# A change to a kernel

A Trainium2 kernel in raw Bass. Each change is traced through the code before it is run; then its result is given, and at the end why.

## The inputs

The reference program's inputs, by name, type and shape:

~~~text
x: float32 [6250, 256]
src: int32 [200000]
dst: int32 [200000]
L0_gnn_W: float32 [3, 256, 256]
L0_gnn_al: float32 [3, 8, 32]
L0_gnn_ar: float32 [3, 8, 32]
L0_gnn_b: float32 [3, 256]
L0_mix_Wq: float32 [256, 256]
L0_mix_Wkv: float32 [512, 256]
L0_mix_Wproj: float32 [256, 256]
L0_mix_bproj: float32 [256]
L0_ffn_gamma: float32 [256]
L0_ffn_beta: float32 [256]
L0_ffn_Wr: float32 [256, 8]
L0_ffn_br: float32 [8]
L0_ffn_W1: float32 [8, 256, 512]
L0_ffn_b1: float32 [8, 512]
L0_ffn_W2: float32 [8, 512, 256]
L0_ffn_b2: float32 [8, 256]
~~~

## The kernel

This version passes the check below. Parts that the changes do not touch are left out, as marked.

~~~python
import numpy as np
import concourse.bass as bass
from concourse import mybir
from contextlib import ExitStack
F32 = mybir.dt.float32
BF16 = mybir.dt.bfloat16
I32 = mybir.dt.int32
U32 = mybir.dt.uint32
U16 = mybir.dt.uint16
ALU = mybir.AluOpType
ACT = mybir.ActivationFunctionType
AX = mybir.AxisListType
P = 128
N = 6250
E = 200000
C = 256
H = 8
D = C // H
LAYERS = 3
NT = -(-N // P)
# ... lines 21 to 28 stand in the diff
CELL = 64
SHIFT = (SLOT // CELL).bit_length() - 1
CELLS = 32
EP = CELLS * CELL * P
NO_NODE = 65535
BIG = 4096
EXT = C + 3 * H
MSG = H * (D + 1)
ROW = MSG + 2 * H
UV = 2 * H
PARTS = 3
# ... lines 40 to 45 stand in the diff
R_LOGIT, R_MAX, R_INDEX, R_D, R_T, R_W12, R_W = 0, 8, 16, 24, 28, 32, 40
SAFE = 60.0
LOW = -1e30
K_ID, K_IOTA, K_BASE, K_VALID, K_CELL, K_CINV, K_TRI, K_LAST, K_MASK, K_ONE, K_NODE = (
    0, P, 2 * P, 2 * P + NT + 1, 2 * P + 2 * NT + 1, 2 * P + 2 * NT + 1 + CELLS, 2 * P + 2 * NT + 1 + 2 * CELLS,
    2 * P + 3 * NT + 1 + 2 * CELLS, 2 * P + 3 * NT + 2 + 2 * CELLS, 3 * P + 3 * NT + 2 + 2 * CELLS,
    4 * P + 3 * NT + 2 + 2 * CELLS)
K_PREV = K_NODE + NT + 1
K_NEXT = K_PREV + NT
K_ALL = K_NEXT + NT
def constants():
    k = np.zeros((P, K_ALL), np.float32)
    p = np.arange(P)[:, None]
    k[:, K_ID:K_IOTA] = np.eye(P)
    k[:, K_IOTA:K_BASE] = np.arange(P)
    k[:, K_BASE:K_VALID] = P * np.arange(NT + 1)
    k[:, K_VALID:K_CELL] = p + P * np.arange(NT) < N
    cell = p * CELLS + np.arange(CELLS)
# ... lines 64 to 73 left out
def build(nc, a, out):
    es = ExitStack()
    with es:
        def sb(name, shape, dt=F32):
            return es.enter_context(nc.sbuf_tensor(name, shape, dt))
        def sem(name):
            return es.enter_context(nc.semaphore(name))
        table = [nc.dram_tensor(f"table{l}", (NP, ROW), F32).ap() for l in range(LAYERS)]
        xnT_d = nc.dram_tensor("xnT_d", (NT, P, C), F32).ap()
        qT_d = nc.dram_tensor("qT_d", (NT, P, C), F32).ap()
        ctl_d = nc.dram_tensor("ctl_d", (NT, CTL), I32).ap()
        dst16_d = nc.dram_tensor("dst16_d", (EP,), U16).ap()
        kc = sb("kc", [P, K_ALL])
        ident, iota = kc[:, K_ID:K_IOTA], kc[:, K_IOTA:K_BASE]
        ones = kc[:, K_ONE:K_ONE + P]
        node = kc[:, K_NODE:K_PREV]
        base, valid = kc[:, K_BASE:K_VALID], kc[:, K_VALID:K_CELL]
        res = sb("res", [P, NT, C])
        wext = sb("wext", [P, LAYERS, 2, EXT])
        b_bc = sb("b_bc", [P, LAYERS, C])
        bproj = sb("bproj", [P, C])
# ... lines 95 to 101 stand in the diff
        wr = sb("wr", [P, 2, EXPERTS])
        gb = sb("gb", [P, 4])
        br = sb("br", [P, EXPERTS])
        eler = sb("eler", [P, NT, 3 * H])
        uv = sb("uv", [P, NT, UV])
        uvb = sb("uvb", [P, NT + 1, PARTS, UV], BF16)
# ... lines 108 to 114 stand in the diff
        lg2 = sb("lg2", [P, CH, UV])
        lg = sb("lg", [P, CH, H])
        ex = sb("ex", [P, CH, H])
        msg = sb("msg", [P, CH, MSG])
        zb = sb("zb", [P, MSG], BF16)
        ctl = sb("ctl", [1, NT, CTL], I32)
        small = sb("small", [P, 256])
        ismall = sb("ismall", [P, 64], I32)
        mv = sb("mv", [P, NT, 2])
        bst = sb("bst", [P, 7, 6])
        bag = sb("bag", [P, 7, 2])
        rstd = sb("rstd", [P, NT])
        deviate = sb("deviate", [P, 1])[:]
        warm = sb("warm", [P, 2])
        xn = sb("xn", [P, 2, C])
        xT = sb("xT", [P, 2, 2, P])
        hrow = sb("hrow", [P, 2, ROW])
        rec = sb("rec", [P, H])
        region = sb("region", [P, 3584])
        dcell = region[:, 0:CELLS * CELL].bitcast(I32).rearrange("p (a b) -> p a b", b=CELL)
# ... lines 135 to 141 stand in the diff
        neg = region[:, 256:768]
        epos = region[:, 768:1280]
        kq = region[:, 1280:1792]
        vx = region[:, 1792:1792 + C + 1]
        ctxm = region[:, 2060:2316].rearrange("p (b n) -> p b n", b=2)
        ksx = region[:, 2316:2572].rearrange("p (b n) -> p b n", b=2)
        qTs = region[:, 2572:2828].rearrange("p (b n) -> p b n", b=2)
        den = region[:, 2828:3084]
        ats = region[:, 3084:3340]
        gT = region[:, 0:1024].rearrange("p (s b n) -> p s b n", s=2, b=HB)
        yacc = region[:, 1024:1536].rearrange("p (s c) -> p s c", s=2)
        rt = region[:, 1536:1600]
        wT = region[0:EXPERTS, 1700:1828]
        mi8 = region[:, 1830:1838].bitcast(U32)
        def by_head(x):
            return x.rearrange("p (h d) -> p h d", h=H)
        bank = [es.enter_context(nc.psum_tensor(f"bank{i}", [P, 512], F32)) for i in range(8)]
        acc = bank[0]
        uv_p = bank[2]
        y_psum = (bank[1], bank[7])
        q_psum = bank[1][:, 0:C]
        tp = hp = bank[3]
# ... lines 164 to 170 stand in the diff
        ctl_out, ctl_in, zeros_ready = sem("ctl_out"), sem("ctl_in"), sem("zeros_ready")
        ranges_ready, prev_ready, d16_ready, d16_out = map(sem, ("ranges_ready", "prev_ready", "d16_ready", "d16_out"))
# ... lines 173 to 179 stand in the diff
                "meta_in", "dst_in", "meta_ready", "gathered",
                "selT_ready", "uv_ready", "logit_ready", "ex_ready", "msg_ready",
                "agg_done", "acc_done", "acc_free"))
        xo_ready, xoT_psum, xoT_ready = (
            [sem(f"{n}{l}") for l in range(LAYERS - 1)] for n in ("xo_ready", "xoT_psum", "xoT_ready"))
        seg_free, seg_meta, seg_rows, seg_max, seg_turned = (
# ... lines 186 to 193 stand in the diff
        qT_in, at_psum, ats_ready, o_psum, o_free = map(sem, ("qT_in", "at_psum", "ats_ready", "o_psum", "o_free"))
        f_var, f_std = sem("f_var"), sem("f_std")
        f_xn, f_tp, f_xT, f_lg, f_d, f_t, f_w, f_wT_p, f_wT, f_h, f_g, f_y, f_yd, f_acc = map(
            sem, ("f_xn", "f_tp", "f_xT", "f_lg", "f_d", "f_t", "f_w", "f_wT_p", "f_wT", "f_h", "f_g",
# ... lines 198 to 205 stand in the diff
            _, values = nc.values_load_multi_w_load_instructions(row, engines=[eng.engine], min_val=0, max_val=TOTAL_MAX)
            return values
        def tile_loads(eng, T):
            row = ctl[0:1, bass.ds(T, 1), 0:5].rearrange("a b c -> a (b c)")
            _, values = nc.values_load_multi_w_load_instructions(row, engines=[eng.engine], min_val=0, max_val=EP - SLOT)
            return values
        def ring_rounds(eng):
            return eng.value_load(ctl[0:1, 0:1, 8:9].rearrange("a b c -> a (b c)"), min_val=NT // LISTS, max_val=TOTAL_MAX // LISTS)
        def exact_asked(eng, l):
# ... lines 215 to 221 stand in the diff
            sp.dma_start(dcell, a["dst"].rearrange("(p a b) -> p a b", p=P, b=CELL)).then_inc(d_in, 16)
            sp.dma_start(kc[:], a["consts"]).then_inc(k_in, 16)
            sp.dma_start(res[:], a["x"].rearrange("(t p) c -> p t c", p=P)).then_inc(x_in, 16)
            for l in range(LAYERS):
                sp.dma_start(wext[:, l, :, 0:C], a["W"][l].rearrange("(k p) c -> p k c", p=P)).then_inc(w_in, 16)
            sp.dma_start(albc, a["al"].rearrange("(a l) c -> a l c", a=1).to_broadcast([P, LAYERS, C])).then_inc(w_in, 16)
            sp.dma_start(arbc, a["ar"].rearrange("(a l) c -> a l c", a=1).to_broadcast([P, LAYERS, C])).then_inc(w_in, 16)
            for dst, src in ((b_bc[:], a["b"].rearrange("(a l) c -> a l c", a=1).to_broadcast([P, LAYERS, C])),
                             (bproj[:], a["bproj"].rearrange("(a c) -> a c", a=1).to_broadcast([P, C])),
                             (br[:], a["br"].rearrange("(a c) -> a c", a=1).to_broadcast([P, EXPERTS])),
# ... lines 232 to 238 stand in the diff
                sp.dma_start(dst, src).then_inc(late_in, 16)
            sp.wait_ge(d16_ready, 1)
            sp.dma_start(dst16_d.rearrange("(p e) -> p e", p=P), d16).then_inc(d16_out, 16)
            sp.wait_ge(ctl_ready, 1)
            sp.dma_start(ctl_d, ismall[0:NT, 16:16 + CTL]).then_inc(ctl_out, 16)
            sp.wait_ge(ctl_out, 16)
            sp.dma_start(ctl[:], ctl_d.rearrange("(a t) c -> a t c", a=1)).then_inc(ctl_in, 16)
            def first_store(T, b):
                sp.wait_ge(xT_ready, T + 1)
                sp.dma_start(xnT_d[bass.ds(T, 1), :, :].rearrange("a p c -> (a p) c"),
                             xT[:, b, :, :].rearrange("p a b -> p (a b)")).then_inc(xT_out[b], 16)
                sp.wait_ge(hp_free[0], T + 3)
                sp.dma_start(table[0][bass.ds(T * P, P), :], hrow[:, b, :]).then_inc(row_out[0][b], 16)
            first_store(0, 0)
            with sp.Fori(0, NT // 2) as i:
                first_store(2 * i + 1, 1)
                first_store(2 * i + 2, 0)
            sp.wait_ge(ctl_in, 16)
            sp.wait_ge(d16_out, 16)
            for l in range(LAYERS):
                def edges_of(g, start, first):
                    return nc.s_assert_within(start + (g - first) * SLOT, 0, EP - SLOT,
                                              skip_runtime_bounds_check_because="a tile's slots end inside the padding")
                with sp.If(exact_asked(sp, l) > 0), sp.Fori(0, NT) as T:
                    start, _, last, shift, first = tile_loads(sp, T)
                    with sp.Fori(first, last + 1) as g:
                        sp.wait_ge(seg_free[l], g + shift)
                        sp.sem_inc(seg_taken, 1)
                        sp.dma_start(meta[:, 0, :, :].rearrange("p c w -> p (c w)"),
                                     a["edges"][bass.ds(2 * edges_of(g, start, first), SLOT * 2)].rearrange("(p f) -> p f", p=P)
                                     ).then_inc(seg_meta[l], 16)
                def load_list(g, start, first):
                    edge, r = edges_of(g, start, first), g % LISTS
                    sp.dma_start(meta[:, bass.ds(r, 1), :, :].rearrange("p a c w -> p (a c w)"),
                                 a["edges"][bass.ds(2 * edge, SLOT * 2)].rearrange("(p f) -> p f", p=P)).then_inc(meta_in[l], 16)
                    sp.dma_start(dstb[:, bass.ds(r, 1), :].rearrange("p a e -> p (a e)"),
                                 dst16_d[bass.ds(edge, SLOT)].rearrange("(a e) -> a e", a=1).to_broadcast([P, SLOT])
                                 ).then_inc(dst_in[l], 16)
                def last_landed(g):
                    landed = sp.snap(16 * g)
                    sp.wait_ge(meta_in[l], landed)
                    sp.wait_ge(dst_in[l], landed)
                    sp.sem_inc(slot_taken, 1)
                def announce_last(g, shift):
                    sp.wait_ge(msg_ready[l], g + shift)
                    sp.sem_inc(meta_ready[l], 1)
                def tile_lists(T):
# ... lines 286 to 296 stand in the diff
                with sp.Fori(1, NT) as T:
# ... lines 298 to 305 stand in the diff
            pool.memset(zb[:], 0.0).then_inc(zeros_ready, 1)
            pool.memset(hrow[:], 1.0).then_inc(zeros_ready, 1)
            pool.wait_ge(ctl_in, 16)
# ... lines 309 to 321 stand in the diff
                    last, shift, first, _, _, _ = tile_slots(pool, T)
                    with pool.Fori(first, last + 1) as g:
                        pool.wait_ge(seg_meta[l], 16 * (g + shift))
                        pool.sem_inc(seg_taken, 1)
                        for c in range(CH):
                            gather_row(0, 0, c, seg_rows[l])
                pool.wait_ge(meta_ready[l], 1)
                for c in range(CH):
# ... lines 330 to 343 stand in the diff
                act.wait_ge(row_out[l][b], 16 * turn)
                act.wait_ge(h_done[l], T + 1)
                act.activation(by_head(hrow[:, b, 0:MSG])[:, :, 0:D], psum[:, 0:C].rearrange("p (h d) -> p h d", h=H), ACT.Copy)
                act.activation(hrow[:, b, MSG:ROW], psum[:, C:C + UV], ACT.Copy)
                act.activation(eler[:, bass.ds(T, 1), :].rearrange("p a c -> p (a c)"), psum[:, C:EXT], ACT.Copy).then_inc(hp_free[l], 1)
            for b in range(2):
                act.sem_inc(row_out[0][b], 16)
                act.sem_inc(xT_out[b], 16)
            act.sem_inc(hp_free[0], 2)
            act.wait_ge(zeros_ready, 2)
            act.wait_ge(var_ready, 1)
            act.activation(rstd[:], rstd[:], ACT.Sqrt).then_inc(std_ready, 1)
            def first_copy(T, b, turn):
                act.wait_ge(xT_out[b], 16 * turn)
                act.wait_ge(xT_psum, T + 1)
                act.activation(xT[:, b, :, :].rearrange("p a b -> p (a b)"), first_tp[b][:, 0:C], ACT.Copy).then_inc(xT_ready, 1)
            first_copy(0, 0, 1)
# ... lines 361 to 371 left out
            def gelu(T, e):
                act.wait_ge(f_h, EXPERTS * T + e + 1)
# ... lines 374 to 385 left out
            def weights_copy(T):
                act.wait_ge(f_wT_p, T + 1)
                act.activation(wT, hp[0:EXPERTS, P:2 * P], ACT.Copy).then_inc(f_wT, 1)
            def store_tile(T):
                act.wait_ge(f_acc, T + 1)
                act.wait_ge(f_out, 16 * (T + 2))
                act.dma_start(out[bass.ds(T * P, P), :], yacc[:, bass.ds(T % 2, 1), :].rearrange("p a c -> p (a c)")
                              ).then_inc(f_out, 16)
            for l in range(LAYERS):
                if l + 1 < LAYERS:
                    act.sem_inc(row_out[l + 1][0], 16)
                    act.sem_inc(hp_free[l + 1], 1)
                if l == 0:
                    act.sem_inc(q_out, 16)
# ... lines 400 to 410 left out
                def next_rows(T):
                    row_copy(T, 0, l + 1, T + 1, hp)
                    act.drain()
                    act.dma_start(table[l + 1][bass.ds(T * P, P), :], hrow[:, 0, :]).then_inc(row_out[l + 1][0], 16)
                def pairs(T, after):
                    last, shift, first, end1, end2, _ = tile_slots(act, T)
                    n0, n1, n2, n3 = (act.snap(v + shift) for v in (first, end1, end2, last))
# ... lines 418 to 430 left out
                def tile(T, previous):
                    def after(part):
# ... lines 433 to 448 left out
                        if part == 4 and l == 0:
                            act.wait_ge(kq_ready, T + 1)
                            act.dma_start(qT_d[bass.ds(T, 1), :, :].rearrange("a p c -> (a p) c"), kq[:, C:2 * C]).then_inc(q_out, 16)
# ... lines 452 to 481 left out
                def load_input(T):
                    act.dma_start(xnTs.rearrange("p b n -> p (b n)"),
                                  xnT_d[bass.ds(T, 1), :, :].rearrange("a p c -> (a p) c")).then_inc(xnT_in, 16)
                def load_queries(T):
                    act.dma_start(qTs.rearrange("p b n -> p (b n)"),
                                  qT_d[bass.ds(T, 1), :, :].rearrange("a p c -> (a p) c")).then_inc(qT_in, 16)
                if l == 0:
                    act.activation(warm[:, 0:1], zb[:, 0:1], ACT.Copy)
                    act.drain()
                    act.activation(warm[:, 1:2], warm[:, 0:1], ACT.Exp)
                    load_input(0)
                if l == 1:
                    load_queries(0)
                if l + 1 < LAYERS:
                    tile(0, None)
                    with act.Fori(1, NT) as T:
                        tile(T, T - 1)
                    turned(NT - 1)
                    next_rows(NT - 1)
                    act.wait_ge(xnT_in if l == 0 else qT_in, 16 * (NT + 1))
                else:
# ... lines 503 to 508 stand in the diff
                    last_tile(2, 0, 1, None)
                    with act.Fori(3, NT) as T:
                        last_tile(T, T - 2, T - 1, T - 3)
                    for part in range(5):
                        experts(part, NT - 2, NT - 1, NT - 3, False)
                    for part in range(5):
                        experts(part, NT - 1, None, NT - 2, False)
                    store_tile(NT - 1)
                if l == 0:
                    act.wait_ge(q_out, 16 * (NT + 1))
        @block.vector
        def _(dve):
            dve_v = nc.vector
            dve.wait_ge(w_in, 16 * (LAYERS + 2))
            hv = hit[:, 0:LAYERS * 2 * C].rearrange("p (l k c) -> p l k c", l=LAYERS, k=2)
            hr = hit[:, 0:LAYERS * 2 * C].rearrange("p (l h d) -> p l h d", l=LAYERS * 2, h=H)
            wflat = wext[:, :, :, :].rearrange("p l k c -> p (l k) c")
            for src, at in ((albc, C), (arbc, C + UV)):
                for l in range(LAYERS):
# ... lines 528 to 532 left out
            def norm_stats(src, to):
                with dve.Fori(0, NT // 7) as i:
# ... lines 535 to 540 left out
                    dve_v.tensor_copy(to[:, bass.ds(7 * i, 7), :], bag[:])
                    dve.drain()
            def res_tile(T):
                return res[:, bass.ds(T, 1), :].rearrange("p a c -> p (a c)")
            dve.wait_ge(x_in, 16)
            dve.wait_ge(k_in, 16)
            norm_stats(lambda i, j: res_tile(7 * i + j), mv)
            dve_v.tensor_scalar(rstd[:], mv[:, :, 1], EPS, None, ALU.add).then_inc(var_ready, 1)
            dve.wait_ge(d_in, 16)
# ... lines 550 to 556 left out
            h1 = hit[:, 0:NC].rearrange("p (t c) -> p t c", t=NT)
            h2 = hit[:, NC:2 * NC].rearrange("p (t c) -> p t c", t=NT)
# ... lines 559 to 570 left out
            dve.sem_inc(flags_ready, 1)
# ... lines 572 to 583 left out
            dve_v.tensor_scalar(d16.rearrange("p (s c q) -> p s c q", c=CH, q=P),
                                dcell.rearrange("p a b -> p (a b)").rearrange("p (s q c) -> p s c q", c=CH, q=P),
# ... lines 586 to 593 left out
            low, high, end, held, rows, share, ring, last = (span[0:NT, at:at + 1] for at in range(8))
# ... lines 595 to 610 left out
            dve_v.tensor_tensor(ring, slots_before, share, ALU.subtract)
            dve_v.tensor_scalar(ismall[0:NT, 4:5], slots_all, -1.0, float(LISTS * TOTAL_MAX + 1), ALU.mult, ALU.add)
            dve_v.tensor_scalar(ismall[0:NT, 5:6], slots_all, float(LISTS - 2), None, ALU.add)
            dve.drain()
            dve_v.tensor_scalar(ismall[0:NT, 4:5], ismall[0:NT, 4:5], LISTS - 1, None, ALU.bitwise_and)
            dve_v.tensor_scalar(out_ctl[:, 8:9], ismall[0:NT, 5:6], LISTS.bit_length() - 1, None, ALU.logical_shift_right)
# ... lines 617 to 624 left out
            dve_v.tensor_tensor(last, ring, held, ALU.add)
# ... lines 626 to 629 left out
            dve_v.tensor_scalar(out_ctl[:, 0:1], low, float(SLOT), None, ALU.mult)
            dve_v.scalar_tensor_tensor(out_ctl[:, 1:2], ring, 1.0, share, ALU.add, ALU.add)
            dve_v.tensor_copy(out_ctl[:, 2:3], last)
            dve_v.tensor_tensor(out_ctl[:, 3:4], pairs_before, ring, ALU.subtract)
            dve_v.tensor_scalar(out_ctl[:, 4:5], ring, 1.0, None, ALU.add)
# ... lines 635 to 638 left out
            dve_v.tensor_scalar(ring, ring, 2.0, None, ALU.add)
            dve.drain()
            dve_v.tensor_tensor(ring, ring, third[:, 0:1], ALU.add)
            dve.drain()
            dve_v.tensor_tensor(third[:, 1:2], third[:, 1:2], ring, ALU.add)
            dve_v.tensor_copy(out_ctl[:, 5:6], ring)
# ... lines 645 to 649 left out
            def first(T, b):
                dve.wait_ge(xn_free, T + 1)
                dve_v.tensor_scalar(xn[:, b, :], res_tile(T), mv[:, bass.ds(T, 1), 0:1].rearrange("p a b -> p (a b)"),
                                    rstd[:, bass.ds(T, 1)], ALU.subtract, ALU.mult).then_inc(xn_ready, 1)
            first(0, 0)
            with dve.Fori(0, NT // 2) as i:
                first(2 * i + 1, 1)
                first(2 * i + 2, 0)
# ... lines 658 to 662 left out
            def largest_two(T):
                lgt, mx, i8 = (rt[:, at:at + 8] for at in (R_LOGIT, R_MAX, R_INDEX))
                dve.wait_ge(f_lg, T + 1)
                dve_v.tensor_tensor(lgt, hp[:, 0:EXPERTS], br[:], ALU.add)
# ... lines 667 to 673 left out
            def weights(T):
                i8, t, w12 = rt[:, R_INDEX:R_INDEX + 8], rt[:, R_T:R_T + 1], rt[:, R_W12:R_W12 + 2]
                wf, tmp = rt[:, R_W:R_W + EXPERTS], rt[:, R_LOGIT:R_LOGIT + EXPERTS]
# ... lines 677 to 680 left out
                dve_v.tensor_scalar(wf, iota[:, 0:EXPERTS], i8[:, 0:1], w12[:, 0:1], ALU.is_equal, ALU.mult)
                dve_v.tensor_scalar(tmp, iota[:, 0:EXPERTS], i8[:, 1:2], w12[:, 1:2], ALU.is_equal, ALU.mult)
# ... lines 683 to 685 left out
            def out_tile(T):
                return yacc[:, bass.ds(T % 2, 1), :].rearrange("p a c -> p (a c)")
            def gather_expert(T, e):
                dve.wait_ge(f_y, EXPERTS * T + e + 1)
# ... lines 690 to 694 left out
            def finish_tile(T):
                dve.wait_ge(f_y, EXPERTS * T + EXPERTS)
                dve_v.tensor_tensor(out_tile(T), out_tile(T), bias_p, ALU.add)
                dve.drain()
                gather_expert(T, EXPERTS - 1)
                dve.sem_inc(f_acc, 1)
# ... lines 701 to 713 left out
                    gather_expert(T, 3)
                    gather_expert(T, 4)
                if part == 4 and T is not None:
                    gather_expert(T, 5)
                    gather_expert(T, 6)
            def exact_maxima(l):
                dve.sem_inc(seg_free[l], 1)
                with dve.If(exact_asked(dve, l) > 0), dve.Fori(0, NT) as T:
                    last, shift, first, _, _, _ = tile_slots(dve, T)
                    dve_v.memset(seg, LOW)
                    with dve.Fori(first, last + 1) as g:
                        dve.wait_ge(seg_rows[l], 16 * CH * (g + shift))
                        dve_v.tensor_scalar(dl[:], meta[:, 0, :, 1:2].rearrange("p c w -> p (c w)"),
                                            base[:, bass.ds(T, 1)], None, ALU.subtract)
                        dve.drain()
                        for c in range(CH):
                            dve_v.tensor_scalar(sel[:, c, :], iota, dl[:, c:c + 1], LOW, ALU.not_equal, ALU.mult)
# ... lines 731 to 737 stand in the diff
                    dve.sem_inc(seg_max[l], 1)
                    dve.wait_ge(seg_turned[l], T + 1)
                    for b in range(2):
                        dve_v.tensor_reduce(small[:, 96 + b * H // 2:96 + (b + 1) * H // 2],
                                            bank[6 + b][:, :].rearrange("p (h e) -> p h e", h=H // 2), AX.X, ALU.max)
                    dve.drain()
                    dve_v.tensor_copy(uv[:, bass.ds(T, 1), 0:H].rearrange("p a h -> p (a h)"), small[:, 96:96 + H])
                    dve.drain()
            def reference_logits(l):
                ext = eler[:, :, :].rearrange("p t c -> p c t")
                dve_v.tensor_reduce(small[:, 0:H], ext[:, 0:H, :], AX.X, ALU.max)
                dve_v.tensor_reduce(small[:, H:2 * H], ext[:, 0:H, :], AX.X, ALU.min)
                dve.drain()
                dve_v.tensor_scalar(small[:, H:2 * H], small[:, H:2 * H], -1.0, None, ALU.mult)
                dve.drain()
                dve.sem_inc(extremes, 1)
                dve.wait_ge(extremesT, l + 1)
# ... lines 755 to 758 left out
                dve.sem_inc(spread, 1)
# ... lines 760 to 776 left out
                c = hit[:, 0:NT * H].rearrange("p (t h) -> p t h", h=H)
# ... lines 778 to 781 left out
                dve.drain()
                dve_v.tensor_tensor(v, v, c, ALU.subtract)
                dve.drain()
                flat = uv[:, :, :]
                rest = hit[:, 1024:1024 + NT * UV].rearrange("p (t c) -> p t c", c=UV)
                part = [uvb[:, 0:NT, i, :] for i in range(PARTS)]
                dve_v.tensor_copy(part[0], flat)
                dve.drain()
                dve_v.tensor_tensor(rest, flat, part[0], ALU.subtract)
                dve.drain()
                dve_v.tensor_copy(part[1], rest)
                dve.drain()
                dve_v.tensor_tensor(rest, rest, part[1], ALU.subtract)
                dve.drain()
                dve_v.tensor_copy(part[2], rest).then_inc(uvb_ready, 1)
            dve_v.memset(uvb[:, NT, :, :], 0.0)
            for l in range(LAYERS):
# ... lines 799 to 806 stand in the diff
                if l == 1:
                    dve.sem_inc(o_free, 1)
                if l == 0:
                    dve.wait_ge(late_in, 16 * LATE)
                    dve_v.tensor_tensor(b_bc[:, 2, :], b_bc[:, 2, :], bproj[:], ALU.add)
                def selectT(g, T, done):
# ... lines 813 to 821 stand in the diff
                    dve.drain()
                    dve.wait_ge(gathered[l], g)
                    dve_v.tensor_tensor(lg2[:], rows_of(g)[:, :, MSG:ROW], lg2[:], ALU.add)
                    dve.drain()
                    dve_v.tensor_tensor(lg[:], lg2[:, :, 0:H], lg2[:, :, H:UV], ALU.max).then_inc(logit_ready[l], 1)
                    selectT(g_next, T_next, selT_ready[l])
                    if opening:
                        dve_v.tensor_scalar(iota_t[:], iota, base[:, bass.ds(T, 1)], None, ALU.add)
                        dve.drain()
                    dve.wait_ge(agg_done[l], n)
                    dve_v.tensor_tensor(sel[:], iota_t[:].unsqueeze(1).to_broadcast([P, CH, P]),
                                        meta[:, bass.ds(g % LISTS, 1), :, 1:2].rearrange("p a c w -> p (a c) w").to_broadcast([P, CH, P]),
                                        ALU.is_equal)
                def messages(g, n):
                    dve.wait_ge(ex_ready[l], n)
                    dve_v.tensor_tensor(
                        msg[:].rearrange("p c (h d) -> p c h d", h=H),
                        rows_of(g)[:, :, 0:MSG].rearrange("p c (h d) -> p c h d", h=H),
                        ex_p.unsqueeze(3).to_broadcast([P, CH, H, D + 1]), ALU.mult).then_inc(msg_ready[l], 1)
                xo = xn[:, 0, :]
                def divide(T):
                    dve.wait_ge(acc_done[l], T + 1)
                    dve_v.tensor_scalar(rec[:], by_head(acc[:, 0:MSG])[:, :, D], 1e-37, None, ALU.max)
# ... lines 845 to 847 left out
                    dve_v.tensor_tensor(by_head(xo), by_head(acc[:, 0:MSG])[:, :, 0:D],
                                        rec[:].unsqueeze(2).to_broadcast([P, H, D]), ALU.mult).then_inc(acc_free[l], 1)
                def activate(T):
# ... lines 851 to 853 left out
                    if l + 1 < LAYERS:
# ... lines 855 to 863 left out
                def pairs(T, previous, after):
                    last, shift, first, end1, end2, g_next = tile_slots(dve, T)
                    n_first = dve.snap(first + shift)
                    logits(T, first, n_first, first + 1, T, True)
                    if previous is not None:
                        divide(previous)
                    messages(first, n_first)
# ... lines 871 to 873 left out
                    for part, (begin, end) in enumerate(((first + 1, end1), (end1, end2), (end2, last))):
                        with dve.Fori(begin, end) as g:
                            n = dve.snap(g + shift)
# ... lines 877 to 879 left out
                    n_last = dve.snap(last + shift)
# ... lines 881 to 893 left out
                def tile(T, previous):
                    def after(part):
# ... lines 896 to 899 left out
                        if l == 0 and part == 3:
# ... lines 901 to 903 left out
                            dve_v.tensor_copy(vx[:, C:C + 1], valid[:, bass.ds(T, 1)])
# ... lines 905 to 911 left out
                if l + 1 < LAYERS:
# ... lines 913 to 919 left out
                else:
                    dve.sem_inc(f_yd, 2)
# ... lines 922 to 941 left out
                if l == 0:
# ... lines 943 to 948 left out
                    dve.sem_inc(ctx_ready, 1)
        @block.tensor
        def _(pe):
            pe.wait_ge(k_in, 16)
# ... lines 953 to 966 left out
            pe.sem_inc(xn_free, 2)
# ... lines 968 to 977 left out
            def first(T, b):
# ... lines 979 to 984 left out
            with pe.Fori(0, NT // 2) as i:
                first(2 * i, 0)
                first(2 * i + 1, 1)
# ... lines 988 to 994 left out
            def route(T):
                pe.wait_ge(f_xT, 2 * (T + 1))
                for c in range(2):
                    last = pe.matmul(hp[:, 0:EXPERTS], xT[:, 0, c, :], wr[:, c, :], start=(c == 0), stop=(c == 1))
                last.then_inc(f_lg, 1)
            def turn_weights(T):
                pe.wait_ge(f_w, T + 1)
                pe.matmul(hp[0:EXPERTS, P:2 * P], rt[:, R_W:R_W + EXPERTS], ident, start=True, stop=True).then_inc(f_wT_p, 1)
            def up(e):
                for k in range(HB):
                    for c in range(2):
                        last = pe.matmul(bank[5 + e % 2][:, k * P:(k + 1) * P], w1[:, e, c, k * P:(k + 1) * P],
                                         xT[:, 0, c, :], start=(c == 0), stop=(c == 1))
                last.then_inc(f_h, 1)
            def down(T, e):
                pe.wait_ge(f_g, EXPERTS * T + e + 1)
                pe.wait_ge(f_yd, EXPERTS * T + e + 1)
                if e + 1 == EXPERTS:
                    pe.wait_ge(f_wT, T + 1)
                    pe.matmul(bias_p, wT, b2[:], start=True, stop=True)
                for k in range(HB):
                    last = pe.matmul(y_psum[e % 2][:, 0:C], gT[:, e % 2, k, :], w2[:, e, k, :],
                                     start=(k == 0), stop=(k == HB - 1))
                last.then_inc(f_y, 1)
# ... lines 1019 to 1024 stand in the diff
                if part in (1, 2, 3) and T is not None:
                    up(2 * part)
                    down(T, 2 * part - 1)
                    if part == 2:
                        turn_weights(T)
                    up(2 * part + 1)
                    down(T, 2 * part)
                if part == 3 and following is not None:
                    if T is not None:
                        pe.wait_ge(f_wT, T + 1)
                    turn_next(following)
                if part == 4 and T is not None:
                    down(T, 7)
            for l in range(LAYERS):
                pe.wait_ge(extremes, l + 1)
                pe.matmul(tp[0:2 * H, 0:P], small[:, 0:2 * H], ident, start=True, stop=True).then_inc(extremesT, 1)
                pe.wait_ge(spread, l + 1)
                pe.matmul(tp[:, 0:2 * H], ones[0:2 * H, :], small[0:2 * H, 32:48], start=True, stop=True).then_inc(spread_done, 1)
                def prepare(T):
                    for c in range(CH):
                        last = pe.matmul(uv_p[:, c * PARTS * UV:(c + 1) * PARTS * UV], selT[:, c * P:(c + 1) * P],
                                         uvb[:, bass.ds(T, 1), :, :].rearrange("p a k w -> p (a k w)"), start=True, stop=True)
                    last.then_inc(uv_ready[l], 1)
                def prepare_next(m, T):
                    pe.wait_ge(selT_ready[l], m)
                    prepare(T)
                with pe.If(exact_asked(pe, l) > 0), pe.Fori(0, NT) as T:
                    pe.wait_ge(seg_max[l], T + 1)
                    for h in range(H):
                        last = pe.transpose(bank[6 + h // 4][:, (h % 4) * P:(h % 4 + 1) * P], seg[:, h, :], ident)
                    last.then_inc(seg_turned[l], 1)
                pe.wait_ge(uvb_ready, l + 1)
                if l == 0:
                    pe.wait_ge(late_in, 16 * LATE)
# ... lines 1059 to 1065 stand in the diff
                    for c in range(CH):
                        last = pe.matmul(acc[:, 0:MSG], sel[:, c, :], msg[:, c, :], start=False, stop=False)
# ... lines 1068 to 1074 stand in the diff
                    zeros(acc[:, 0:MSG], True, False)
                    aggregate(m0)
                    after(0)
                    for part, (begin, end) in enumerate(((m0 + 1, m1), (m1, m2), (m2, m3))):
                        with pe.Fori(begin, end) as m:
                            prepare_next(m, T)
                            aggregate(m)
                        after(1 + part)
                    prepare_next(m3, T + 1)
                    aggregate(m3)
                    zeros(acc[:, 0:MSG], False, True).then_inc(acc_done[l], 1)
                    after(4)
                def turn_last(T):
                    pe.wait_ge(xo_ready[l], T + 1)
                    pe.wait_ge(hp_free[l + 1], T + 1)
                    turn_tile(xn[:, 0, :], xoT_psum[l])
                def project_last(T):
# ... lines 1092 to 1128 left out
                if l + 1 < LAYERS:
# ... lines 1130 to 1149 left out
def kernel(**inputs):
# ... lines 1151 to 1153 left out
    edges = np.zeros((EP, 2), np.int32)
# ... lines 1155 to 1159 left out
    named = {
        "x": x, "edges": edges.reshape(-1), "dst": np.ascontiguousarray(edges[:, 1]), "consts": constants(),
        "W": v["L0_gnn_W"], "al": v["L0_gnn_al"].reshape(LAYERS, C), "ar": v["L0_gnn_ar"].reshape(LAYERS, C),
        "b": v["L0_gnn_b"], "wqT": v["L0_mix_Wq"].T, "wkvT": v["L0_mix_Wkv"].T, "wpT": v["L0_mix_Wproj"].T,
        "bproj": v["L0_mix_bproj"], "br": v["L0_ffn_br"], "Wr": v["L0_ffn_Wr"], "W1": v["L0_ffn_W1"],
        "b1": v["L0_ffn_b1"].reshape(EXPERTS * HB, P).T, "W2": v["L0_ffn_W2"], "b2": v["L0_ffn_b2"],
# ... lines 1166 to 1177 left out
~~~

## The check

Each version is built for the chip and then run in the instruction-level simulator with its race detector on. The run must end, and the outputs must be finite and agree with the reference within bounds. A version can fail by a data race, a semaphore race, a deadlock, NaN or inf, wrong values, a read of memory that it has not written, or a refusal by the build. The simulator fills memory that was never written with NaN and refuses most reads of bytes that still belong to an earlier tile.

## Change 1, to the kernel above

~~~diff
--- before.py
+++ after.py
@@ -21,8 +21,8 @@
 NP = NT * P
 CH = 4
 SLOT = CH * P
-RING = 4
-LISTS = 2 * RING
+RINGS = (8, 8, 4)
+LISTS = 8
 LEAST = 5
 CTL = 9
 THIRD = 21846
@@ -40,6 +40,7 @@
 EXPERTS = 8
 HID = 512
 HB = HID // P
+SHELF = RINGS[-1] * CH * ROW + EXPERTS * 2 * HID
 SLOPE = 0.2
 LEAK = 0.01
 EPS = 1e-5
@@ -95,7 +96,6 @@
         wqT = sb("wqT", [P, 2, C])
         wkvT = sb("wkvT", [P, 2, 2 * C])
         wpT = sb("wpT", [P, 2, C])
-        w1 = sb("w1", [P, EXPERTS, 2, HID])
         w2 = sb("w2", [P, EXPERTS, HB, C])
         b1 = sb("b1", [P, EXPERTS * HB])
         b2 = sb("b2", [EXPERTS, C])
@@ -108,7 +108,7 @@
         meta = sb("meta", [P, LISTS, CH, 2], I32)
         dstb = sb("dstb", [P, LISTS, SLOT], U16)
         iota_t = sb("iota_t", [P, P])
-        gat = sb("gat", [P, RING, CH, ROW])
+        shelf = sb("shelf", [P, SHELF])
         dl = sb("dl", [P, CH])
         sel = sb("sel", [P, CH, P])
         selT = sb("selT", [P, SLOT], BF16)
@@ -135,7 +135,9 @@
         albc = region[:, 2048:2048 + LAYERS * C].rearrange("p (l c) -> p l c", c=C)
         arbc = region[:, 2816:2816 + LAYERS * C].rearrange("p (l c) -> p l c", c=C)
         d16 = msg[:, :, :].rearrange("p c m -> p (c m)")[:, 0:EP // P // 2].bitcast(U16)
-        hit = gat[:, :, :, :].rearrange("p a b c -> p (a b c)")
+        gat = [shelf[:, 0:ring * CH * ROW].rearrange("p (a b c) -> p a b c", b=CH, c=ROW) for ring in RINGS]
+        w1 = shelf[:, SHELF - EXPERTS * 2 * HID:].rearrange("p (e k h) -> p e k h", e=EXPERTS, k=2)
+        hit = shelf
         xnTs = region[:, 0:256].rearrange("p (b n) -> p b n", b=2)
         span_flag = ismall[0:1, 8:9]
         seg = msg[:, :, :].rearrange("p c m -> p (c m)")[:, 0:H * P].rearrange("p (h n) -> p h n", h=H)
@@ -164,7 +166,7 @@
         ex_p = bank[4][:, 0:CH * H].rearrange("p (c h) -> p c h", h=H)
         first_tp, first_hp = (tp, bank[2]), (bank[4], bank[5])
         bias_p = y_psum[1][:, C:2 * C]
-        x_in, k_in, w_in, d_in, late_in = map(sem, ("x_in", "k_in", "w_in", "d_in", "late_in"))
+        x_in, k_in, w_in, d_in, late_in, w1_in = map(sem, ("x_in", "k_in", "w_in", "d_in", "late_in", "w1_in"))
         ext_ready, var_ready, std_ready, flags_ready, flagsT_ready, slots_ready, sums_ready, ctl_ready = map(
             sem, ("ext_ready", "var_ready", "std_ready", "flags_ready", "flagsT_ready", "slots_ready", "sums_ready",
                   "ctl_ready"))
@@ -173,7 +175,7 @@
         xn_ready, xn_free, xT_psum, xT_ready = map(sem, ("xn_ready", "xn_free", "xT_psum", "xT_ready"))
         xT_out = [sem("xT_out0"), sem("xT_out1")]
         h_done, hp_free = ([sem(f"{n}{l}") for l in range(LAYERS)] for n in ("h_done", "hp_free"))
-        row_out = [[sem(f"row_out{l}_{b}") for b in range(2)] for l in range(LAYERS)]
+        row_out = [[sem(f"row_out{l}_{b}") for b in range(1 if l else 2)] for l in range(LAYERS)]
         (meta_in, dst_in, meta_ready, gathered, selT_ready, uv_ready, logit_ready, ex_ready,
          msg_ready, agg_done, acc_done, acc_free) = (
             [sem(f"{n}{l}") for l in range(LAYERS)] for n in (
@@ -186,8 +188,8 @@
             [sem(f"{n}{l}") for l in range(LAYERS)] for n in ("seg_free", "seg_meta", "seg_rows", "seg_max", "seg_turned"))
         extremes, extremesT, spread, spread_done, span_ready, uvb_ready, slot_taken, seg_taken, round_taken = map(
             sem, ("extremes", "extremesT", "spread", "spread_done", "span_ready", "uvb_ready", "slot_taken", "seg_taken", "round_taken"))
-        selT_first = [sem(f"selT_first{l}") for l in range(LAYERS)]
-        slot_in = [[sem(f"slot_in{l}_{r}") for r in range(RING)] for l in range(LAYERS)]
+        selT_first = sem("selT_first")
+        slot_in = [[sem(f"slot_in{l}_{r}") for r in range(RINGS[l])] for l in range(LAYERS)]
         xnT_in, mix_psum, neg_ready, exp_ready, v_ready, kq_ready, mix_free, q_out, ctx_done, ctx_ready = map(
             sem, ("xnT_in", "mix_psum", "neg_ready", "exp_ready", "v_ready", "kq_ready", "mix_free", "q_out",
                   "ctx_done", "ctx_ready"))
@@ -198,8 +200,8 @@
                   "f_y", "f_yd", "f_acc"))
         f_out = sem("f_out")
         ROWS = [[16 * (NT // 2 + 2), 16 * (NT // 2 + 1)]] + [[16 * (NT + 1), 0]] * (LAYERS - 1)
-        LATE = 12
-        AHEAD = RING + 1
+        LATE = 11
+        AHEAD = [ring if ring == LISTS else ring + 1 for ring in RINGS]
         block = es.enter_context(nc.Block())
         def tile_slots(eng, T):
             row = ctl[0:1, bass.ds(T, 1), 2:8].rearrange("a b c -> a (b c)")
@@ -215,7 +217,7 @@
             eng.wait_ge(ctl_in, 16)
             eng.wait_ge(span_ready, l + 1)
             return eng.value_load(span_flag, min_val=0, max_val=1)
-        SLOTS_MAX = EP // SLOT + RING
+        SLOTS_MAX = EP // SLOT + LISTS
         TOTAL_MAX = NT * SLOTS_MAX
         @block.sync
         def _(sp):
@@ -232,7 +234,6 @@
                              (wqT[:], a["wqT"].rearrange("(k p) c -> p k c", p=P)),
                              (wkvT[:], a["wkvT"].rearrange("(k p) c -> p k c", p=P)),
                              (wpT[:], a["wpT"].rearrange("(k p) c -> p k c", p=P)),
-                             (w1[:, :, :, :], a["W1"].rearrange("e (k p) h -> p e k h", p=P)),
                              (w2[:, :, :, :], a["W2"].rearrange("e (k p) c -> p e k c", p=P)),
                              (b1[:], a["b1"]), (b2[:], a["b2"]), (gb[:], a["gb"]),
                              (wr[:], a["Wr"].rearrange("(k p) c -> p k c", p=P))):
@@ -286,11 +287,19 @@
                     start, unshared, last, shift, first = tile_loads(sp, T)
                     if isinstance(T, int):
                         load_list(first, start, first)
+                        sp.wait_ge(msg_ready[l], AHEAD[l])
+                        sp.sem_inc(slot_taken, 1)
                         unshared = first + 1
                     with sp.Fori(unshared, last + 1) as g:
                         last_landed(g)
-                        load_list(g, start, first)
-                        announce_last(g, shift)
+                        if RINGS[l] == LISTS:
+                            sp.sem_inc(meta_ready[l], 1)
+                            sp.wait_ge(msg_ready[l], g + shift)
+                            sp.sem_inc(slot_taken, 1)
+                            load_list(g, start, first)
+                        else:
+                            load_list(g, start, first)
+                            announce_last(g, shift)
                 sp.sem_inc(meta_in[l], 16)
                 sp.sem_inc(dst_in[l], 16)
                 tile_lists(0)
@@ -298,8 +307,9 @@
                     tile_lists(T)
                 _, _, last, shift, _ = tile_loads(sp, NT - 1)
                 last_landed(last + 1)
-                announce_last(last + 1, shift)
-                sp.sem_inc(meta_ready[l], 1)
+                if RINGS[l] < LISTS:
+                    sp.wait_ge(msg_ready[l], last + 1 + shift)
+                sp.sem_inc(meta_ready[l], 2)
             sp.wait_ge(f_out, 16 * (NT + 2))
         @block.gpsimd
         def _(pool):
@@ -309,13 +319,13 @@
             rounds = ring_rounds(pool)
             for l in range(LAYERS):
                 def gather_row(m, r, c, s_done):
-                    pool.indirect_dma_start(gat[:, r, c, :], None, table[l],
+                    pool.indirect_dma_start(gat[l][:, r, c, :], None, table[l],
                                             bass.IndirectOffsetOnAxis(meta[:, m, c, 0:1].bitcast(U32), 0)
                                             ).then_inc(s_done, 16)
                 def announce(r, turn):
                     pool.wait_ge(slot_in[l][r], 16 * CH * turn)
                     pool.sem_inc(gathered[l], 1)
-                for b in range(2):
+                for b in range(len(row_out[l])):
                     if ROWS[l][b]:
                         pool.wait_ge(row_out[l][b], ROWS[l][b])
                 with pool.If(exact_asked(pool, l) > 0), pool.Fori(0, NT) as T:
@@ -330,14 +340,14 @@
                     gather_row(1, 1, c, slot_in[l][1])
                 with pool.Fori(0, rounds) as i:
                     for j in range(LISTS):
-                        m, before, r = (j + 2) % LISTS, (j + 1) % RING, (j + 2) % RING
+                        m, before, r = (j + 2) % LISTS, (j + 1) % RINGS[l], (j + 2) % RINGS[l]
                         pool.wait_ge(meta_ready[l], LISTS * i + j + 2)
                         pool.sem_inc(round_taken, 1)
                         for c in range(CH):
                             gather_row(m, r, c, slot_in[l][r])
                             if c + 2 == CH:
-                                announce(before, 2 * i + j // RING + 1)
-                announce(1, 2 * rounds + 1)
+                                announce(before, LISTS // RINGS[l] * i + j // RINGS[l] + 1)
+                announce(1, LISTS // RINGS[l] * rounds + 1)
         @block.scalar
         def _(act):
             def row_copy(T, b, l, turn, psum):
@@ -503,6 +513,8 @@
                     act.wait_ge(late_in, 16 * LATE)
                     act.sem_inc(f_out, 16)
                     act.sem_inc(f_out, 16)
+                    act.wait_ge(uvb_ready, LAYERS)
+                    act.dma_start(w1, a["W1"].rearrange("e (k p) h -> p e k h", p=P)).then_inc(w1_in, 16)
                     warm_exp()
                     last_tile(0, None, None, None)
                     last_tile(1, None, 0, None)
@@ -731,7 +743,7 @@
                         dve.drain()
                         for c in range(CH):
                             for h in range(H):
-                                dve_v.scalar_tensor_tensor(seg[:, h, :], sel[:, c, :], gat[:, 0, c, MSG + h:MSG + h + 1],
+                                dve_v.scalar_tensor_tensor(seg[:, h, :], sel[:, c, :], gat[l][:, 0, c, MSG + h:MSG + h + 1],
                                                            seg[:, h, :], ALU.add, ALU.max)
                             dve.drain()
                         dve.sem_inc(seg_free[l], 1)
@@ -799,8 +811,8 @@
                 dve.wait_ge(hp_free[l], NT + (2 if l == 0 else 1))
                 reference_logits(l)
                 dve.drain()
-                dve.sem_inc(msg_ready[l], AHEAD)
-                dve.sem_inc(selT_ready[l], AHEAD)
+                dve.sem_inc(msg_ready[l], AHEAD[l])
+                dve.sem_inc(selT_ready[l], AHEAD[l])
                 dve.sem_inc(agg_done[l], 1)
                 dve.sem_inc(acc_free[l], 1)
                 dve.wait_ge(ctl_in, 16)
@@ -813,9 +825,9 @@
                     dve.wait_ge(meta_ready[l], g)
                     dve_v.tensor_scalar(selT[:], dstb[:, bass.ds(g % LISTS, 1), :].rearrange("p a e -> p (a e)"),
                                         node[:, bass.ds(T, 1)], None, ALU.is_equal).then_inc(done, 1)
-                selectT(1, 0, selT_first[l])
+                selectT(1, 0, selT_first)
                 def rows_of(g):
-                    return gat[:, bass.ds(g % RING, 1), :, :].rearrange("p a c w -> p (a c) w")
+                    return gat[l][:, bass.ds(g % RINGS[l], 1), :, :].rearrange("p a c w -> p (a c) w")
                 def logits(T, g, n, g_next, T_next, opening=False):
                     dve.wait_ge(uv_ready[l], n)
                     dve_v.tensor_reduce(lg2[:], uv_p[:, 0:CH * PARTS * UV].rearrange("p (c k w) -> p c w k", k=PARTS, w=UV), AX.X, ALU.add)
@@ -1019,6 +1031,8 @@
             def experts(part, T, following):
                 if part == 0 and T is not None:
                     route(T)
+                    if isinstance(T, int) and T == 0:
+                        pe.wait_ge(w1_in, 16)
                     up(0)
                     up(1)
                     down(T, 0)
@@ -1059,7 +1073,7 @@
                     pe.sem_inc(mix_free, 1)
                     for b in range(2):
                         zeros(bank[6 + b][:, 0:C + 1], True, False)
-                pe.wait_ge(selT_first[l], 1)
+                pe.wait_ge(selT_first, l + 1)
                 prepare(0)
                 def aggregate(m):
                     pe.wait_ge(msg_ready[l], m)
@@ -1068,7 +1082,7 @@
                     last.then_inc(agg_done[l], 1)
                 def pairs(T, after):
                     last, shift, first, end1, end2, _ = tile_slots(pe, T)
-                    ahead = pe.snap(shift + AHEAD)
+                    ahead = pe.snap(shift + AHEAD[l])
                     m0, m1, m2, m3 = (pe.snap(v + ahead) for v in (first, end1, end2, last))
                     prepare_next(m0, T)
                     pe.wait_ge(acc_free[l], T + 1)
~~~

### Trace

**Step 1, the diff in order.**
- Constants: `RING` becomes `RINGS = (8, 8, 4)`; `LISTS` stays 8; `SHELF` is new.
- Buffers: `w1` and `gat` leave SBUF and `shelf` replaces both; `gat[l]`, `w1` and `hit` become views of it.
- Semaphores: `w1_in` is added, `row_out[l][1]` is dropped for l≥1, `selT_first` becomes one, and `slot_in` has `RINGS[l]` entries per layer.
- `LATE` is 11, `AHEAD` is [8, 8, 5], and `SLOTS_MAX` adds `LISTS`.
- SP: the W1 load is removed, a `msg_ready` wait is added after list 1, the loop is reordered for rings of 8, and the layer tail changes.
- Pool: ring indices and turns per layer.
- ACT: W1 loads in layer 2 after `uvb_ready`.
- DVE: `gat[l]`, `AHEAD[l]`, `selT_first`. PE: a `w1_in` wait, `selT_first` at `l + 1`, `AHEAD[l]`.

**Step 2, sizes and views.** ROW = 264 + 16 = 280, so one slot is 4·280 = 1120 floats. SHELF = 4480 + 8192 = 12672 floats, or 50688 bytes. The old pair took 17920 + 32768 = 50688 bytes, so SBUF use is unchanged. `gat[0]` and `gat[1]` cover 0:8960, `gat[2]` covers 0:4480, and `w1` covers 4480:12672. Layer 2 rows and `w1` are disjoint; layer 0 and 1 slots 4 to 7 overlap `w1`. Printed `hit` slices (among them those ending at 1536 and 1808 floats) lie below 4480. Unprinted slices had to fit the old 4480, so they also miss `w1`.

**Step 3, semaphore count.** The change adds 8 in `slot_in` and 1 `w1_in`, and removes 2 `selT_first` and 2 `row_out`: net +5. The printed declarations sum to about 156. The Trainium skill's overview page gives 256 per NeuronCore; it does not say here how many the build keeps. No refusal can be derived.

**Step 4, `row_out` and `LATE`.** `next_rows` uses b = 0, ACT pre-increments `row_out[l + 1][0]`, and Pool iterates `range(len(row_out[l]))`. SP touches b = 1 only for layer 0. No printed use reaches a missing entry. Late loads are b, bproj, br, wqT, wkvT, wpT, w2, b1, b2, gb, wr: 11, matching `LATE`.

**Step 5, Pool turns.** For ring 8, iteration i, j gathers list 8i+j+2 and announces list 8i+j+1 in slot (j+1)%8. That slot's use count is i+1; the formula gives 1·i + 0 + 1. At j=7, i=0 it is list 8, slot 0, turn 1. For ring 4, j=4, i=1: list 13, slot 1, fourth use; the formula gives 2+1+1 = 4. The closing `announce(1, …)` is list 8·rounds+1, turn rounds+1 or 2·rounds+1. The pad `(… - slots_all + 1) & 7` makes the total ≡ 1 mod 8, so the last list is exactly that one.

**Step 6, is a ring slot overwritten early?** For ring 8, SP at g runs `last_landed(g)` (list g-1 landed, `meta_in` = 16g), `sem_inc(meta_ready[l], 1)` (value g-1), `wait_ge(msg_ready[l], g + shift)`, then `load_list(g…)`. `msg_ready` is 8+n after pair n, so n ≥ g-8+shift.
- g=2: needs 2, has 8; passes.
- g=9: needs 9, so pair 1 is done before meta slot 1 is rewritten.
- g=100: pairs of list 92 are done. A list shared by two tiles has its last pair at 92+shift of a tile no later than the loading one, and shift never falls, so both pairs are covered.

Gather k needs `meta_ready ≥ k`, raised after load k, which already waited for messages of list k-8. DVE's `messages` follow `gathered`, so Pool's reads of the old metadata have also ended. Row slot and metadata slot are both safe.

**Step 7, can gather 1 hit live `hit` scratch?** With ring 8, `meta_ready` would otherwise rise before any `msg_ready` wait. The added `sp.wait_ge(msg_ready[l], AHEAD[l])` sits before the loop. DVE raises that semaphore after `reference_logits(l)` and `dve.drain()`. The line closes it. DVE's own path to that increment needs no `meta_ready`, so no cycle arises.

**Step 8, deadlock in the ring.** `gathered` for g needs `meta_ready ≥ g+1`, hence load g+1 issued, needing n ≥ g+1+shift'-8. Pairs completed before g number g+shift-1. It holds while shift' - shift ≤ 6; neighbouring lists differ by one or so. Layer 2 keeps the old order with AHEAD 5.

**Step 9, layer tails.** `meta_ready` gets last-1 increments in the loop plus 2, giving last+1 as before. Ring 8 drops the final `msg_ready` wait. Can layer l+1's `load_list(1)` then overwrite slot 1, which holds the last list (≡ 1 mod 8)? First comes `exact_asked(sp, l)`, with `eng.wait_ge(span_ready, l + 1)`. Its increment is unprinted; the value it announces comes from the spread computed in `reference_logits`, which DVE reaches after finishing the previous layer's pairs. The suspicion closes on that wait, with the increment's exact place unseen.

**Step 10, W1 load.** ACT issues it after `act.wait_ge(uvb_ready, LAYERS)`. The third increment is the last copy of `reference_logits(2)`. By then DVE has waited `gathered[1]` for every list through 8·rounds+1 and read the rows, so no layer 1 gather or read touches 4480:8960. ACT's input to that point, `hp_free[2]` = NT+1, is given by `next_rows(NT - 1)` earlier in its own stream, and DVE's exact path uses SP, Pool and PE. No cycle shows. ACT is HWDGE, the transfer neither casts nor transposes, and its descriptors per engine are few: 8 partitions times 16 runs of 2 KiB.

**Step 11, the reader.** `up` alone reads `w1`. PE waits `w1_in` 16 before `up(0)` when T is the Python integer 0. PE's calls are unprinted; ACT's mirror passes 0 as a literal in `last_tile(2, 0, 1, None)`. Later tiles follow in queue order. 16 is the full count the DMA page demands.

**Step 12, `selT_first` and AHEAD.** DVE raises it once per layer and PE waits l+1. DVE's layer 1 increment depends on PE's layer 0 `uv_ready`, so increments cannot run ahead of the wait. `msg_ready` and `selT_ready` start at `AHEAD[l]`, and PE adds `AHEAD[l]` to m; pair 1 waits 9 or 6, matching.

**Step 13, bounds.** `SLOTS_MAX` is 520 and `TOTAL_MAX` 25480; 8·25480+1 = 203841 is exact in fp32, and its low three bits remain 1, as the padding needs.

**Step 14, weighing.** No printed line yields a fault. The riskiest new access is the W1 DMA over layer 1's slots 4 to 7, closed by `act.wait_ge(uvb_ready, LAYERS)`. Next is the removed tail wait, closed by `span_ready`. Remaining doubt lies in the semaphore budget and unprinted call sites. The forecast is a pass.

Verdict before the run: it passes the check (chance of passing: 82 in 100).

### Result

The version passed the check. It also gave the right result on a Trainium2 chip.

## Why change 1 passed

A near version failed with a data race:

~~~text
RaceCondition: Single-core race (core 0)
WRITE(shelf) without proper synchronization with prior op WRITE(shelf) that updates slot_in0_1 to 16, but this WRITE only waited on slot_in0_1 >= 0. The prior op is SDMA packets on SWDGE queue 0 (qPoolDynamic) engines 0,1,2,3,4,5,6,7,8,9,10,11,12,13,14,15 (#0 on engine 0).
Prior Instruction I-1394 :  PL DMACopy out=[dt.float32@shelf_set+1120:[[12672, 128], [1, 280]]] in=[dt.float32@table0_set:[[280, 6272], [1, 280]], dt.uint32@meta_set+8:[[64, 128], [1, 1]], R[Pool_last_index_1392]] queue=qPoolDynamic mode=Copy oob_is_err=True cce_op=AluOpType.bypass single_packet=False ant_dge_precooked=False  update:S[slot_in0_1]+=16
[cut]
~~~

From that version to this one:

~~~diff
--- before.py
+++ after.py
@@ -288,4 +288,6 @@
                     if isinstance(T, int):
                         load_list(first, start, first)
+                        sp.wait_ge(msg_ready[l], AHEAD[l])
+                        sp.sem_inc(slot_taken, 1)
                         unshared = first + 1
                     with sp.Fori(unshared, last + 1) as g:
~~~

The risky place is the first gather of layer 0. `hit = shelf`, so `reference_logits` keeps scratch in the floats that `gat[0]` uses: `rest` covers 1024:1808 and row slot 1 covers 1120:2240.

The kernel before the change was protected by `announce_last`. It waited on `msg_ready[l]`, which is 0 until DVE adds `AHEAD` after `reference_logits(l)`, and only then raised `meta_ready[l]`.

For rings of 8 the change raises `meta_ready[l]` first: at g = 2 it becomes 1 with no `msg_ready` wait ahead of it in the loop. The added `sp.wait_ge(msg_ready[l], AHEAD[l])` restores the order, because DVE reaches `sem_inc(msg_ready[l], AHEAD[l])` only after `reference_logits(l)` and `dve.drain()`.

The near version lacks that wait. Its message names I-1394, a Pool gather at `shelf_set+1120` updating `slot_in0_1` to 16, which is the gather of list 1 into slot 1. A second write to `shelf` had waited only on `slot_in0_1 >= 0`. That write is cut from the message; it is likely a DVE scratch write through `hit`. The two differing lines are the wait and `sem_inc(slot_taken, 1)`; the wait is what orders the pair.

The deciding rule, from the code and the message, is that aliased bytes need a semaphore path from the scratch's last use to the gather.

The trace in hindsight. The forecast was right. Step 7 decided it: it asked whether gather 1 can hit live `hit` scratch and closed that with the added `msg_ready` wait, the line whose absence gives the near version's race. Step 14 ranked the W1 load as the riskiest access instead, a different place from the one the near run exposed. Steps 9, 10 and 11 leaned on left-out lines: the `span_ready` increment, the pair loops' call sites and PE's call with T = 0. The result settles the semaphore budget left open in step 3, since the version built, and shows no fault at those sites in the runs made.

To carry over. When a ready signal is moved ahead of a wait in a ring whose buffer also serves as scratch, check what still holds back the first transfer into the ring until the scratch's last use, not only the reuse of slots on later turns.
